# A change to a kernel

A Trainium2 kernel in raw Bass. Each change is traced through the code before it is run; then its result is given, and at the end why.

## The inputs

From the reference program:

~~~python
kernel_name = 'mk_perceiver_d4_seqx_r4_7a2e2a'
~~~

The reference program's inputs, by name, type and shape:

~~~text
x: float32 [8, 64, 256]
ctx_1024: float32 [8, 1601, 256]
mask_BxS2_if1: int32 [8, 1601]
L0_xattn_gamma_media: float32 [256]
L0_xattn_beta_media: float32 [256]
L0_xattn_gamma_lat: float32 [256]
L0_xattn_beta_lat: float32 [256]
L0_xattn_Wq: float32 [256, 1024]
L0_xattn_bq: float32 [1024]
L0_xattn_Wkv: float32 [256, 2048]
L0_xattn_bkv: float32 [2048]
L0_xattn_Wo: float32 [1024, 256]
L0_xattn_bo: float32 [256]
L0_attn_ln1_w: float32 [4, 256]
L0_attn_ln1_b: float32 [4, 256]
L0_attn_attn_w: float32 [4, 256, 768]
L0_attn_attn_b: float32 [4, 768]
L0_attn_aproj_w: float32 [4, 256, 256]
L0_attn_aproj_b: float32 [4, 256]
L0_attn_ln2_w: float32 [4, 256]
L0_attn_ln2_b: float32 [4, 256]
L0_attn_fc_w: float32 [4, 256, 1024]
L0_attn_fc_b: float32 [4, 1024]
L0_attn_mproj_w: float32 [4, 1024, 256]
L0_attn_mproj_b: float32 [4, 256]
L0_ffn_gate_w: float32 [256, 8]
L0_ffn_gate_b: float32 [8]
L0_ffn_sw1: float32 [1, 256, 512]
L0_ffn_sb1: float32 [1, 512]
L0_ffn_sw2: float32 [1, 256, 256]
L0_ffn_sb2: float32 [1, 256]
L0_ffn_rw1: float32 [8, 256, 512]
L0_ffn_rb1: float32 [8, 512]
L0_ffn_rw2: float32 [8, 256, 256]
L0_ffn_rb2: float32 [8, 256]
L1_xattn_Wq: float32 [256, 256]
L1_xattn_Wk: float32 [256, 256]
L1_xattn_Wv: float32 [256, 256]
L1_xattn_Wo: float32 [256, 256]
L1_attn_Wq: float32 [256, 256]
L1_attn_Wk: float32 [256, 64]
L1_attn_Wv: float32 [256, 64]
L1_attn_Wo: float32 [256, 256]
L1_ffn_router_kernel_DE: float32 [256, 8]
L1_ffn_kernel_gating_EDF: float32 [8, 256, 512]
L1_ffn_kernel_up_EDF: float32 [8, 256, 512]
L1_ffn_kernel_down_EFD: float32 [8, 512, 256]
L2_xattn_Wq: float32 [256, 256]
L2_xattn_Wo: float32 [256, 256]
L2_attn_Wq: float32 [256, 256]
L2_attn_Wk: float32 [256, 256]
L2_attn_Wv: float32 [256, 256]
L2_attn_Wff: float32 [256, 256]
L2_attn_bff: float32 [256]
L2_ffn_switch_w: float32 [256, 8]
L2_ffn_switch_b: float32 [8]
L2_ffn_w1: float32 [8, 256, 1024]
L2_ffn_b1: float32 [8, 1024]
L2_ffn_w2: float32 [8, 1024, 256]
L2_ffn_b2: float32 [8, 256]
L3_xattn_Wq: float32 [256, 256]
L3_xattn_bq: float32 [256]
L3_xattn_Wk: float32 [256, 256]
L3_xattn_bk: float32 [256]
L3_xattn_Wv: float32 [256, 256]
L3_xattn_bv: float32 [256]
L3_xattn_Wo: float32 [256, 256]
L3_xattn_bo: float32 [256]
L3_attn_Wd: float32 [2, 256, 64]
L3_attn_bd: float32 [2, 64]
L3_attn_Wi: float32 [2, 256, 64]
L3_attn_bi: float32 [2, 64]
L3_attn_A_log: float32 [2, 64]
L3_attn_Wo: float32 [2, 64, 256]
L3_attn_bo: float32 [2, 256]
L3_attn_Ws: float32 [2, 64, 256]
L3_attn_bs: float32 [2, 256]
L3_attn_gamma: float32 [256]
L3_attn_beta: float32 [256]
L3_ffn_rw: float32 [8, 256]
L3_ffn_rb: float32 [8]
L3_ffn_w1: float32 [8, 256, 1024]
L3_ffn_b1: float32 [8, 1024]
L3_ffn_w2: float32 [8, 1024, 256]
L3_ffn_b2: float32 [8, 256]
L3_ffn_sw1: float32 [256, 1024]
L3_ffn_sb1: float32 [1024]
L3_ffn_sw2: float32 [1024, 256]
L3_ffn_sb2: float32 [256]
~~~

## The kernel

This version passes the check below. Parts that the changes do not touch are left out, as marked.

~~~python
from contextlib import ExitStack
import numpy as np
import concourse.bass as bass
from concourse import mybir
F32 = mybir.dt.float32
F32R = mybir.dt.float32r
I32 = mybir.dt.int32
ALU = mybir.AluOpType
ACT = mybir.ActivationFunctionType
AX = mybir.AxisListType
ds = bass.ds
P = 128
B, S, D = 8, 64, 256
N = B * S
T = N // P
K2 = D // P
KEYS = 1601
FULL = KEYS // P
TAIL = KEYS - FULL * P
KT = FULL + 1
H0, DH0 = 8, 128
H = 16
HD = D // H
# ... lines 24 to 45 left out
def program(nc, A, out):
    with ExitStack() as ctx:
        def sb(name, shape, dt=F32):
            return ctx.enter_context(nc.sbuf_tensor(name, shape, dt))
        def sem(name):
            return ctx.enter_context(nc.semaphore(name))
# ... lines 52 to 76 left out
        wp = [sb(f"wp_{i}", [P, 4, K2, D]) for i in range(2)]
        SCRATCH = 30700
        scratch_at = nc.sbuf_base
        scratch = sb("scratch", [P, SCRATCH])
        ROUNDED_AT, ROUNDED = 3368, 26624
        rounded = nc.alloc_sbuf_tensor_at("rounded", [P, ROUNDED], F32R,
# ... lines 83 to 86 left out
        ps = ctx.enter_context(nc.psum_tensor("ps", [P, 8, CHUNK], F32))
# ... lines 88 to 98 left out
        def carve(*shapes, start=0, memory=scratch, ends=None):
            at, views = start, []
            for shape in shapes:
                n = int(np.prod(shape))
                v = memory[:, at:at + n]
                if len(shape) == 2:
                    v = v.rearrange("p (a b) -> p a b", a=shape[0])
                if len(shape) == 3:
                    v = v.rearrange("p (a b c) -> p a b c", a=shape[0], b=shape[1])
                views.append(v)
                at += n
            assert at <= (ROUNDED if memory is rounded else SCRATCH), at
            if ends is not None:
                ends.append(at)
            return views
        THREE = (("hi", "hi"), ("hi", "lo"), ("lo", "hi"))
        ident = const("ident")
        one_row = ones[0:1, :]
        def bank(i, w=CHUNK, p=P):
            return ps[0:p, i, 0:w]
# ... lines 119 to 124 left out
        wp_loaded = [sem("wp_loaded0"), sem("wp_loaded1")]
# ... lines 126 to 129 left out
        ctx_loaded = sem("ctx_loaded")
        latent_keys_loaded = sem("latent_keys_loaded")
        lw_loaded = sem("layer_weights_loaded")
        def ln_dve(dve, s, n, src, dst, scale=None, bias=None):
# ... lines 134 to 144 left out
            for t in range(T):
                dve.tensor_scalar(dst[:, t, :], src[:, t, :], ln_mv[:, t, 0:1], ln_rs[:, t:t + 1],
                                  ALU.subtract, ALU.mult).then_inc(ln_norm, 1)
# ... lines 148 to 178 left out
        def own(v):
            return v.bitcast(F32)
# ... lines 181 to 183 left out
        def ffn_pe(pe, loads, c, h0, hidden, b2row):
            nh = 8
            pe.wait_ge(ffn_w[0], 48 * loads)
# ... lines 187 to 214 left out
        class Moe:
            def __init__(self, name, experts, nh, func, glu, router, rbias, rule, b1, b2, m0, c0, h0, g0, loads0):
# ... lines 217 to 229 left out
                ends = []
# ... lines 231 to 261 left out
            def pe(self, pe, s):
# ... lines 263 to 304 left out
                for e in range(self.experts):
                    c, h, g, loads = self.counts(e)
# ... lines 307 to 329 left out
            def act_weights(self, act, e):
                c, h, g, loads = self.counts(e)
                act.wait_ge(ffn_w[e % 2], 48 * loads)
# ... lines 333 to 336 left out
            def dve_weights(self, dve, e):
                dve.wait_ge(self.w1_high, self.m0 + e + 1)
                dve.tensor_tensor(self.first_layer(e, "lo"), w1[e % 2][:, :, 0:self.width],
                                  own(self.first_layer(e, "hi")), ALU.subtract).then_inc(self.w1_split, 1)
                dve.wait_ge(self.w2_high, self.m0 + e + 1)
                dve.tensor_tensor(self.second_layer(e, "lo"), w2[e % 2][:, 0:self.nh, :],
                                  own(self.second_layer(e, "hi")), ALU.subtract).then_inc(self.w2_split, 1)
            def act(self, act, s):
                act.wait_ge(stage_done, s)
                act.activation(self.hT["hi"], hT[:, :, :], ACT.Copy).then_inc(self.x_high, 1)
# ... lines 347 to 352 left out
                for e in range(self.experts):
                    c, h, g, loads = self.counts(e)
# ... lines 355 to 373 left out
            def dve(self, dve, s):
                bc = lambda v: v.unsqueeze(2).to_broadcast([P, T, E])
                dve.wait_ge(stage_done, s)
                dve.wait_ge(self.x_high, self.o + 1)
                dve.tensor_tensor(self.hT["lo"], hT[:, :, :], own(self.hT["hi"]), ALU.subtract)\
# ... lines 379 to 384 left out
                dve.tensor_tensor(self.lg, logits, bc(self.mx), ALU.subtract).then_inc(self.shifted, 1)
# ... lines 386 to 423 left out
                if self.rule == "capacity":
# ... lines 425 to 434 left out
                    dve.tensor_scalar(self.mx[0:E, 0:1], t3[:, N - 1:N], float(CAP), None, ALU.min)
                    dve.wait_ge(self.kept_sum, 1)
                    dve.tensor_scalar(t4, bank(3, N, E), -1.0, 1.0, ALU.mult, ALU.add)
# ... lines 438 to 449 left out
                    dve.tensor_scalar(self.cwT[0:E + 1, :], bank(4, N, E + 1), const("rest9", E + 1), None, ALU.add)\
# ... lines 451 to 454 left out
                elif self.b2 is not None:
                    dve.wait_ge(self.cwT_psum, self.turns + 1)
                    dve.tensor_copy(self.cwT[0:nE, :], bank(1, N, nE)).then_inc(self.cwT_ready, 1)
# ... lines 458 to 464 left out
                for e in range(self.experts):
                    c, h, g, loads = self.counts(e)
                    for j in range(self.nh):
                        high, low = self.hid["hi"][:, j, :], self.hid["lo"][:, j, :]
# ... lines 469 to 482 left out
                        dve.tensor_tensor(low, full, own(high), ALU.subtract).then_inc(hid_ready, 1)
# ... lines 484 to 492 left out
        LNAMES = ("q_psum", "q_ready", "k_psum", "k_ready", "v_psum", "v_ready", "scores_psum", "shifted", "exp",
# ... lines 494 to 496 left out
        class Local:
            def __init__(self, order, slot, loads, scale, kvsrc=None, masked=False, bo=None):
                self.order, self.slot, self.loads, self.masked, self.bo = order, slot, loads, masked, bo
                (self.q_psum, self.q_ready, self.k_psum, self.k_ready, self.v_psum, self.v_ready, self.s_psum,
# ... lines 501 to 503 left out
                (self.src64, self.q, self.k, self.v, self.sm, self.pT, self.oT, self.mx, self.rs, self.rc, self.maskt,
                 self.keyrow, self.keyraw) = carve(
                    (K2, N), (K2, 2 * N), (K2, N), (4, N), (H // 2, N), (H // 2, N), (K2, N), (H // 2, B),
                    (H // 2, B), (H // 2, B), (N,), (N,), (N,))
                self.qbd = self.q.rearrange("p g (b h q) -> p g b h q", b=B, h=2)
                self.kvsrc = self.src64 if kvsrc is None else kvsrc
                self.scale = {HD ** -0.5: "head_scale", D ** -0.5: "model_scale"}[scale]
# ... lines 511 to 525 left out
            def pe_turn(self, pe, p):
                pe.wait_ge(self.normed, 8 * self.order + p + 1)
# ... lines 528 to 530 left out
            def pe_pv(self, pe, p):
                g, jj = p // 4, p % 4
                pe.wait_ge(self.pT_ready, 8 * self.order + max(p, 1) + 1)
                if p == 0:
                    pe.wait_ge(self.v_ready, 4 * self.order + 4)
# ... lines 536 to 545 left out
            def pe(self, pe, s):
                W, o = wp[self.slot], self.order
                pe.wait_ge(stage_done, s)
                pe.wait_ge(wp_loaded[self.slot], 64 * self.loads)
# ... lines 550 to 552 left out
                for g in range(K2):
                    for k in range(K2):
                        ins = pe.matmul(bank(g), W[:, 0, k, g * P:(g + 1) * P], hT[:, k, :], start=(k == 0),
                                        stop=(k == K2 - 1))
                    ins.then_inc(self.q_psum, 1)
                    if g == 0 and self.masked:
                        pe.wait_ge(latent_keys_loaded, 32)
                    for k in range(K2):
                        ins = pe.matmul(bank(2 + g), W[:, 1, k, g * P:(g + 1) * P], self.kvsrc[:, k, :],
                                        start=(k == 0), stop=(k == K2 - 1))
                    ins.then_inc(self.k_psum, 1)
                pe.wait_ge(self.q_ready, 2 * o + 2)
# ... lines 565 to 568 left out
                for i in range(4):
                    for k in range(K2):
                        ins = pe.matmul(ps[:, 4 + i // 2, (i % 2) * D:(i % 2 + 1) * D],
                                        self.kvsrc[:, k, i * P:(i + 1) * P], W[:, 2, k, :], start=(k == 0),
                                        stop=(k == K2 - 1))
                    if i % 2:
                        ins.then_inc(self.v_psum, 1)
# ... lines 576 to 584 left out
                for t in range(T):
# ... lines 586 to 588 left out
                    for k in range(K2):
                        pe.wait_ge(self.oT_ready, 4 * o + 2 * k + 2)
                        ins = pe.matmul(y, self.oT[:, k, t * P:(t + 1) * P], W[:, 3, k, :],
                                        start=(k == 0 and not self.bo), stop=(k == K2 - 1))
                    ins.then_inc(self.y_ps, 1)
            def act_turned(self, act, p):
                act.wait_ge(self.pT_psum, 8 * self.order + p + 1)
                act.activation(self.pT[:, p, :], bank(self.at(p)), ACT.Copy).then_inc(self.pT_ready, 1)
            def act(self, act, s):
                o = self.order
                act.wait_ge(stage_done, s)
                for g in range(K2):
                    act.wait_ge(self.q_psum, 2 * o + g + 1)
# ... lines 602 to 604 left out
                    ins.then_inc(self.q_ready, 1)
                act.wait_ge(self.v_zeroed, o + 1)
                for i in range(4):
                    if i % 2 == 0:
                        act.wait_ge(self.v_psum, 2 * o + i // 2 + 1)
                    act.activation(self.v[:, i, :].rearrange("p (a c d) -> p a c d", a=8, d=HD)[:, :, 0:4:3, :],
                                   ps[:, 4 + i // 2, (i % 2) * D:(i % 2 + 1) * D]
                                   .rearrange("p (a c d) -> p a c d", a=8, d=HD), ACT.Copy).then_inc(self.v_ready, 1)
# ... lines 613 to 625 left out
            def pool(self, pool, s):
                pool.wait_ge(stage_done, s)
                pool.memset(self.v, 0.0).then_inc(self.v_zeroed, 1)
                for p in range(8):
                    pool.wait_ge(self.recip, 8 * self.order + p + 1)
# ... lines 631 to 633 left out
            def dve_sums(self, dve, p):
                dve.wait_ge(self.expd, 8 * self.order + p + 1)
# ... lines 636 to 638 left out
            def dve(self, dve, s):
                o = self.order
# ... lines 641 to 652 left out
                for g in range(K2):
                    dve.wait_ge(self.k_psum, 2 * o + g + 1)
                    dve.tensor_copy(self.k[:, g, :], bank(2 + g)).then_inc(self.k_ready, 1)
                for p in range(8):
# ... lines 657 to 661 left out
                    dve.tensor_tensor(self.sm[:, p, :].rearrange("p (b k) -> p b k", b=B), scores,
                                      self.mx[:, p, :].unsqueeze(2).to_broadcast([P, B, S]), ALU.subtract)\
# ... lines 664 to 672 left out
        class Cross:
            WIDE = KEYS + 1
            VH = HD + 1
            WIDTHS = [CHUNK, CHUNK, CHUNK, KEYS - 3 * CHUNK]
            TILES = [P] * FULL + [TAIL]
            TURNS = [range(c, min(c + 4, KT)) for c in range(0, KT, 4)]
            EXPS = ((0, CHUNK), (CHUNK, 2 * CHUNK), (2 * CHUNK, KEYS))
# ... lines 680 to 712 stand in the diff
                    self.heads.append([groups[:, :, g, 0:HG * self.VH].rearrange("p t (h c) -> p t h c", c=self.VH)
                                       for g in range(K2)])
                flat = "p a b -> p (a b)"
                self.p = [w1[i].rearrange(flat)[:, 0:KEYS] for i in range(2)]
                self.pT = [w2[i].rearrange(flat)[:, 0:KT * P].rearrange("p (t r) -> p t r", t=KT) for i in range(2)]
                self.oT = hn[:, :, :].rearrange("p t d -> p (t d)").rearrange("p (k n) -> p k n", k=K2)
# ... lines 719 to 721 left out
            def U(self, b):
                return B * self.order + b
            def span(self, c, kind):
                w = self.WIDTHS[c]
                return c * CHUNK, (w + 1 if kind == "k" and c == 3 else w)
            def slots(self, b, j):
                k = (b, 1, j) if j < 4 else (b + 1, 0, j - 4)
                if self.shared:
                    return k, [(b, (3, 4, 5, 6, 7)[j]) if j < 5 else (b + 1, j - 5)]
                v = ([(b, 5), (b, 6)], [], [], [(b + 1, 0)], [(b + 1, 1)], [(b + 1, 2)], [(b + 1, 3)], [(b + 1, 4)])[j]
# ... lines 732 to 742 stand in the diff
            def pe_v(self, pe, b, i, into):
                if self.shared:
                    m, c = i // 4, i % 4
                    pe.wait_ge(self.k_lo, 8 * self.U(b) + i + 1)
                    pe.wait_ge(self.halves_ready, 1)
                    for a, kt in enumerate(self.TURNS[c]):
                        n = self.TILES[kt]
                        for quad in range(2):
                            ins = pe.matmul(ps[0:n, into, a * P + quad * 64:a * P + quad * 64 + 64],
                                            self.stacks[:, 2 * m + quad, kt * P:kt * P + n], self.halves,
# ... lines 753 to 765 stand in the diff
                for c in which:
                    if J:
                        pe.wait_ge(self.exp_done, 3 * J - 2 + min(c, 2))
                    if pair == 0:
                        pe.wait_ge(self.k_lo, 8 * self.U(b) + 4 * m + c + 1)
                        pe.wait_ge(self.qbd_ready, 2 * self.U(b) + m + 1)
                    a, w = self.span(c, "k")
                    quad, at = 2 * m + pair // 2, (pair % 2) * 2 * S
                    keys = self.stacks[:, quad, a:a + w]
                    pe.matmul(bank(c, w), self.q_all[:, quad, at:at + 2 * S], keys, start=True, stop=False)
                    pe.matmul(bank(c, w), self.q_low[:, quad, at:at + 2 * S], keys, start=False, stop=True)\
                        .then_inc(self.s_psum, 1)
            def pe_turn(self, pe, J, turns):
                for c in turns:
# ... lines 780 to 786 left out
                    for i, kt in enumerate(self.TURNS[c]):
# ... lines 788 to 791 left out
            def pe_pv(self, pe, b, j):
                J = self.nj * self.U(b) + j
                if j == 0 and self.U(b):
                    pe.wait_ge(self.rows_taken, self.U(b))
                pe.wait_ge(self.v_kept, self.nv(b) + (7 if not self.shared else 4 + 4 * (j // 4)))
                v, pT = self.v[b % 2], self.pT[J % 2]
                for kt in range(KT):
# ... lines 799 to 803 left out
                    for hh in range(2):
                        at, h = 32 * (2 * (kt % 2) + hh), 2 * j + hh
                        ins = pe.matmul(ps[at:at + 32, 6, j * S:(j + 1) * S],
                                        v[0:n, self.v_at(kt, h):self.v_at(kt, h) + 32],
                                        pT[0:n, kt, hh * S:(hh + 1) * S],
                                        start=(kt < 2), stop=(kt >= KT - 2))
                if j == self.nj - 1:
                    ins.then_inc(self.pv_psum, 1)
            def v_at(self, kt, h):
                return kt * self.VW + (h // HG) * self.VG + (h % HG) * self.VH
            def pe_rows(self, pe, b):
                pe.wait_ge(self.pv_copied, self.U(b) + 1)
                acc = self.acc.rearrange("p (g j q) -> p g j q", g=K2, j=4)
                for i, name in enumerate(("sel_rows", "sel_sums")):
# ... lines 818 to 821 left out
            def pe(self, pe, s):
                W = wp[self.slot]
                pe.wait_ge(stage_done, s)
                pe.wait_ge(wp_loaded[self.slot], 64 * self.loads)
                for quad in range(4):
                    for half in range(2):
                        for k in range(K2):
                            ins = pe.matmul(ps[64 * half:64 * half + 64, quad, :],
# ... lines 830 to 836 stand in the diff
                    pe.wait_ge(self.k_lo, 8 * self.U(0) + i + 1)
                    self.pe_v(pe, 0, i, 4 + i)
                pe.wait_ge(self.v_kept, self.nv(0) + 2)
                if not self.shared:
                    self.pe_v(pe, 0, 4, 5)
                    pe.wait_ge(self.v_kept, self.nv(0) + 4)
                pe.wait_ge(self.q_ready, 4 * self.order + 4)
                for b in range(B):
                    u = self.U(b)
                    for j in range(self.nj):
# ... lines 847 to 857 left out
                        if k[0] < B:
                            pe.wait_ge(self.k_lo, 8 * self.U(k[0]) + 4 * k[1] + k[2])
# ... lines 860 to 862 left out
                        for vb, i in v:
                            if vb < B:
                                pe.wait_ge(self.v_kept, self.nv(vb) + i)
# ... lines 866 to 869 left out
                last = self.nj * self.U(B)
# ... lines 871 to 873 left out
                pe.wait_ge(self.oT_final, self.order + 1)
                for t in range(T):
                    if self.biased:
                        pe.matmul(bank(t, D), one_row, row("bo3"), start=True, stop=False)
                    for k in range(K2):
                        ins = pe.matmul(bank(t, D), self.oT[:, k, t * P:(t + 1) * P], W[:, 3, k, :],
                                        start=(k == 0 and not self.biased), stop=(k == K2 - 1))
                    ins.then_inc(self.y_ps, 1)
# ... lines 882 to 898 stand in the diff
                quads = slice(2 * m, 2 * m + 2)
                shape = [P, 2, 4, S]
                q = own(self.q["hi"])[:, quads, b * S:(b + 1) * S].unsqueeze(2).to_broadcast(shape)
                pool.tensor_tensor(self.q_all[:, quads, :].rearrange("p a (h q) -> p a h q", h=4), q,
                                   const("head_of4").unsqueeze(1).unsqueeze(3).to_broadcast(shape), ALU.mult)
                for i in range(2):
                    quad = 2 * m + i
                    q = own(self.q["lo"])[:, quad, b * S:(b + 1) * S].unsqueeze(1).to_broadcast([P, 4, S])
                    ins = pool.tensor_tensor(self.q_low[:, quad, :].rearrange("p (h q) -> p h q", h=4), q,
                                             const(("head_of4_top", "head_of4_end")[i]).unsqueeze(2)
                                             .to_broadcast([P, 4, S]), ALU.mult)
                ins.then_inc(self.qbd_ready, 1)
            def pool(self, pool, s):
                pool.wait_ge(stage_done, s)
                for v, heads in zip(self.v, self.heads):
                    pool.memset(v, 0.0)
                    pool.drain()
                    for group in heads:
                        pool.memset(group[:, :, :, HD], 1.0)
# ... lines 918 to 933 stand in the diff
                a, w = self.span(c, "k")
                act.wait_ge(self.k_psum, 8 * self.U(b) + 4 * m + c + 1)
                for half in range(2):
                    rows_ = slice(64 * half, 64 * half + 64)
                    o, i = self.stacks[rows_, 2 * m + half, a:a + w], ps[rows_, at, 0:w]
                    if self.biased:
# ... lines 940 to 946 left out
            def act_v(self, act, b, i, at):
                act.wait_ge(self.v_psum, self.nv(b) + i + 1)
                act.wait_ge(self.v_ones, self.order + 1)
                if self.shared:
                    m, tiles = i // 4, self.TURNS[i % 4]
                    n = self.TILES[tiles[0]]
                    ins = act.activation(self.heads[b % 2][m][0:n, tiles[0]:tiles[-1] + 1, :, 0:HD],
                                         bank(at, len(tiles) * P, n).rearrange("p (t h d) -> p t h d", h=HG, d=HD),
                                         ACT.Copy)
                else:
                    tiles = range(2 * i, min(2 * i + 2, KT))
                    n = self.TILES[tiles[0]]
                    every = self.v[b % 2][:, 0:KT * self.VW].rearrange("p (t h c) -> p t h c", t=KT, c=self.VH)
                    ins = act.activation(every[0:n, tiles[0]:tiles[-1] + 1, :, 0:HD],
                                         bank(at, len(tiles) * D, n).rearrange("p (t h d) -> p t h d", h=H, d=HD),
# ... lines 962 to 972 left out
            def act_exp(self, act, J, g):
                a, z = self.EXPS[g]
                act.wait_ge(self.max_ready, J + 1)
                act.activation(self.p[J % 2][:, a:z], ps[:, 0:4, :].rearrange("p a b -> p (a b)")[:, a:z], ACT.Exp,
                               bias=self.st[:, J % 2:J % 2 + 1]).then_inc(self.exp_done, 1)
            def act_rows(self, act, b):
                act.wait_ge(self.pv_psum, self.U(b) + 1)
                act.activation(self.acc, bank(6), ACT.Copy).then_inc(self.pv_copied, 1)
            def act(self, act, s):
# ... lines 982 to 984 left out
                for i in range(3 if self.shared else 5):
                    self.act_v(act, 0, i, (4, 5, 6, 7, 5)[i])
                for b in range(B):
                    for j in range(self.nj):
                        k, v = self.slots(b, j)
                        J = self.nj * self.U(b) + j
# ... lines 991 to 996 left out
                        self.act_exp(act, J, 2)
                        for vb, i in v:
                            if vb < B:
                                self.act_v(act, vb, i, 5)
                        if j == 0 and b:
# ... lines 1002 to 1012 stand in the diff
                for half in range(2):
                    rows_, other = slice(64 * half, 64 * half + 64), slice(64 - 64 * half, 128 - 64 * half)
                    high = own(self.stacks)[rows_, 2 * m + half, a:a + w]
                    o, i = self.stacks[other, 2 * m + half, a:a + w], ps[rows_, at, 0:w]
                    if self.biased:
                        ins = dve.scalar_tensor_tensor(out=o, in0=i, scalar=cols[rows_, self.bk(m)], in1=high,
                                                       op0=ALU.add, op1=ALU.subtract)
                    else:
                        ins = dve.tensor_tensor(o, i, high, ALU.subtract)
                ins.then_inc(self.k_lo, 1)
            def dve_max(self, dve, J):
                part = self.st[:, 4 + 4 * (J % 2):8 + 4 * (J % 2)]
# ... lines 1025 to 1028 left out
                dve.tensor_reduce(self.st[:, J % 2:J % 2 + 1], part, AX.X, ALU.max, negate=True)\
# ... lines 1030 to 1034 left out
            def dve_rows(self, dve, b):
                dve.wait_ge(self.rows_psum, self.U(b) + 1)
                dve.reciprocal(self.rden, bank(6)[:, 2 * S:4 * S])
                dve.drain()
                dve.tensor_tensor(self.oT[:, :, b * S:(b + 1) * S],
                                  bank(6)[:, 0:2 * S].rearrange("p (g q) -> p g q", g=K2),
# ... lines 1041 to 1048 stand in the diff
                    if self.biased:
                        dve.tensor_scalar(qf, bank(quad), col("bq3_quads", quad), HD ** -0.5, ALU.add, ALU.mult)
                    else:
                        dve.tensor_scalar(qf, bank(quad), HD ** -0.5, None, ALU.mult)
                    dve.drain()
                    dve.tensor_copy(self.q["hi"][:, quad, :], qf)
                    dve.drain()
                    dve.tensor_tensor(self.q["lo"][:, quad, :], qf, own(self.q["hi"])[:, quad, :], ALU.subtract)\
                        .then_inc(self.q_ready, 1)
                    dve.drain()
                    self.dve_k(dve, 0, 0, quad, 4 + quad)
                for b in range(B):
                    for j in range(self.nj):
                        k, v = self.slots(b, j)
                        J = self.nj * self.U(b) + j
# ... lines 1064 to 1071 stand in the diff
                        if k[0] < B:
                            self.dve_k(dve, *k, 7)
                for c in (2, 3):
                    self.dve_turn(dve, self.nj * self.U(B) - 1, c)
                self.dve_rows(dve, B - 1)
                dve.drain()
# ... lines 1078 to 1081 left out
                for t in range(T):
                    dve.wait_ge(self.y_ps, 4 * self.order + t + 1)
                    dve.tensor_tensor(x[:, t, :], bank(t, D), x[:, t, :], ALU.add)
                dve.drain().then_inc(stage_done, 1)
        class First:
            KEYS_ALL = KEYS + S
            WIDE = KEYS + S + 1
            TILES = [P] * FULL + [TAIL, S]
            TURNS = [range(c, min(c + 4, KT + 1)) for c in range(0, KT + 1, 4)]
            GROUPS = [range(c, min(c + 4, KT)) for c in range(0, KT, 4)]
            WIDTHS = [CHUNK, CHUNK, CHUNK, KEYS + S - 3 * CHUNK]
            EXPS = ((0, CHUNK), (CHUNK, 2 * CHUNK), (2 * CHUNK, KEYS + S))
            def __init__(self):
                self.nj = H0 // 2
                names = ("q_psum", "q_kept", "qp_psum", "qp_copied", "q_split", "var", "std", "norm", "gained",
                         "x_psum", "x_high", "x_low", "rows_psum", "rows_kept", "latents", "affine", "s_psum",
                         "max_ready", "exp_done", "pT_psum", "pT_by_act", "pT_by_dve", "o_psum", "o_taken", "u_psum",
                         "u_kept", "heads_psum", "heads_by_act", "heads_by_dve", "y_psum", "pads")
                (self.q_psum, self.q_kept, self.qp_psum, self.qp_copied, self.q_split, self.var, self.std, self.norm,
                 self.gained, self.x_psum, self.x_hi, self.x_lo, self.rows_psum, self.rows_kept, self.latents,
# ... lines 1102 to 1104 left out
                self.loaded = [sem(f"x0_ctx_loaded{g}") for g in range(4)]
                W = self.WIDE
                (self.p0, self.p1) = carve((W,), (W,))
                self.p = (self.p0, self.p1)
                ends = []
                xs = carve((K2, W), (K2, W), (K2, W), (K2, W), memory=rounded, ends=ends)
                self.xT = ({"hi": xs[0], "lo": xs[1]}, {"hi": xs[2], "lo": xs[3]})
                at = ROUNDED_AT + ends[0]
                x_at = [ROUNDED_AT, ROUNDED_AT + 2 * K2 * W]
                m_at = [at + i * (KT + 1) * D for i in range(3)]
                (m0, m1, m2, self.pT, self.g_row, self.st) = carve(
                    (KT + 1, D), (KT + 1, D), (KT + 1, D), (KT + 1, P), (D,), (64,), start=at)
                self.m = (m0, m1, m2)
                (self.wq,) = carve((K2, 1024), start=m_at[1])
                (self.wkT,) = carve((8, D), start=m_at[2])
                (self.qT,) = carve((H0, N), start=x_at[1])
                self.oT = self.qT
                self.wv, self.wo = carve((K2, 1024), (8, D), start=x_at[0])
                self.qp = w_all[:, 0:K2 * H0 * N].rearrange("p (k h n) -> p k h n", k=K2, h=H0)
                half = K2 * H0 * S
                part = lambda i: wp_rounded[:, i * half:(i + 1) * half].rearrange("p (k n) -> p k n", k=K2)
                self.q = ({"hi": part(0), "lo": part(1)}, {"hi": part(2), "lo": part(3)})
                self.rows = x0
                self.o = hn
            def sp(self, sp, ctx_rows):
# ... lines 1130 to 1133 left out
                for b in range(1, B):
                    if b == 1:
                        sp.wait_ge(self.q_psum, H0)
# ... lines 1137 to 1144 left out
            def sp_ctx(self, sp, ctx_rows, b):
                m = self.m[b % 3]
                for g in range(3):
                    if b:
                        sp.wait_ge(self.loaded[g], 16 * b)
                    sp.dma_start(m[:, 4 * g:4 * g + 4, :],
                                 ctx_rows[b, g * CHUNK:(g + 1) * CHUNK, :].rearrange("(t p) d -> p t d", p=P))\
                        .then_inc(self.loaded[g], 16)
                if b:
                    sp.wait_ge(self.loaded[3], 16 * b)
                sp.dma_start(m[0:TAIL, FULL, :], ctx_rows[b, FULL * P:KEYS, :]).then_inc(self.loaded[3], 16)
            def pool_pads(self, pool, i):
                for part in ("hi", "lo"):
                    pool.memset(own(self.xT[i][part])[:, :, self.WIDE - 1], 0.0)
                pool.drain().then_inc(self.pads, 1)
            def pool(self, pool):
                self.pool_pads(pool, 0)
                pool.wait_ge(self.affine, 16)
                for b in range(B):
                    m = self.m[b % 3]
                    for g, tiles in enumerate(self.GROUPS):
# ... lines 1166 to 1177 left out
                    high, low = (self.q[b % 2][i].rearrange("p k (h q) -> p (k h) q", q=S) for i in ("hi", "lo"))
                    pool.tensor_copy(high, src)
                    pool.drain()
                    pool.tensor_tensor(low, src, own(high), ALU.subtract).then_inc(self.q_split, 1)
            def pe_x(self, pe, b, i, into):
                g, f = i // 2, i % 2
                pe.wait_ge(self.gained, 4 * b + g + 1)
                for a, kt in enumerate(self.GROUPS[g]):
                    n = self.TILES[kt]
                    ins = pe.transpose(ps[:, into, a * P:a * P + n], self.m[b % 3][0:n, kt, f * P:(f + 1) * P],
                                       ident[0:n, 0:n])
                ins.then_inc(self.x_psum, 1)
            def pe_slice7(self, pe, b, i):
                pe.wait_ge(self.x_lo, 8 * b + i)
# ... lines 1192 to 1194 left out
            def pe_u(self, pe, b, f, into=7):
                pe.wait_ge(self.o_taken, self.nj * (b + 1))
                for j in range(self.nj):
                    ins = pe.transpose(ps[:, into, j * P:(j + 1) * P], self.o[:, j, f * P:(f + 1) * P], ident)
                ins.then_inc(self.u_psum, 1)
            def pe_scores(self, pe, b, j, c):
# ... lines 1201 to 1203 left out
                if j == 0:
                    if c == 0:
                        pe.wait_ge(self.q_split, b + 1)
                    pe.wait_ge(self.x_lo, 8 * b + 2 * c + 2)
# ... lines 1208 to 1210 left out
                for n, (i, x_) in enumerate(THREE):
                    for k in range(K2):
                        ins = pe.matmul(bank(c, w), self.q[b % 2][i][:, k, 2 * j * S:(2 * j + 2) * S],
                                        self.xT[b % 2][x_][:, k, a:a + w], start=(n == 0 and k == 0),
                                        stop=(n == 2 and k == K2 - 1))
                ins.then_inc(self.s_psum, 1)
            def pe_turn(self, pe, J, c):
# ... lines 1218 to 1220 left out
                for i, kt in enumerate(self.TURNS[c]):
                    n, a = self.TILES[kt], (kt * P if kt < KT else KEYS)
                    ins = pe.transpose(ps[0:n, 4 + c % 2, i * P:(i + 1) * P], self.p[J % 2][:, a:a + n], ident)
                ins.then_inc(self.pT_psum, 1)
            def pe_pv(self, pe, J):
# ... lines 1226 to 1228 left out
                for kt in range(KT + 1):
# ... lines 1230 to 1233 left out
                    ins = pe.matmul(bank(6, D), self.pT[0:n, kt, :], self.m[b % 3][0:n, kt, :], start=(kt == 0),
                                    stop=(kt == KT))
                ins.then_inc(self.o_psum, 1)
            def pe(self, pe, s):
                pe.wait_ge(stage_done, s)
                pe.wait_ge(x0_loaded, 32)
                for h in range(H0 + 1):
                    if h < H0:
# ... lines 1242 to 1246 left out
                        ins.then_inc(self.q_psum, 1)
# ... lines 1248 to 1254 left out
                    if h >= 5:
                        for f in range(K2):
                            if h > 5:
                                pe.wait_ge(self.x_lo, 2 * (h - 6) + f + 1)
# ... lines 1259 to 1309 left out
            def act_x(self, act, b, i, at):
# ... lines 1311 to 1313 left out
                act.activation(self.xT[b % 2]["hi"][:, f, a:a + w], bank(at, w), ACT.Copy).then_inc(self.x_hi, 1)
# ... lines 1315 to 1320 left out
            def act_exp(self, act, J):
# ... lines 1322 to 1324 left out
                for g, (a, z) in enumerate(self.EXPS):
                    act.activation(self.p[q][:, a:z], flat[:, a:z], ACT.Exp, bias=self.st[:, q:q + 1],
                                   accum_out=self.st[:, 4 + 3 * q + g:5 + 3 * q + g]).then_inc(self.exp_done, 1)
# ... lines 1328 to 1376 left out
            def dve_stats(self, dve, b, g):
                m, tiles = self.m[b % 3], self.GROUPS[g]
                dve.wait_ge(self.loaded[g], 16 * (b + 1))
# ... lines 1380 to 1400 left out
            def dve_x(self, dve, b, i, at):
                g, f = i // 2, i % 2
                a, w = g * CHUNK, min(CHUNK, KEYS - g * CHUNK)
                dve.wait_ge(self.x_hi, 8 * b + i + 1)
                dve.tensor_tensor(self.xT[b % 2]["lo"][:, f, a:a + w], bank(at, w),
                                  own(self.xT[b % 2]["hi"])[:, f, a:a + w], ALU.subtract).then_inc(self.x_lo, 1)
# ... lines 1407 to 1447 left out
            def dve(self, dve, s):
# ... lines 1449 to 1451 left out
                for h in range(H0):
                    if 1 <= h <= 4:
                        self.dve_norm(dve, 0, h - 1)
                    dve.wait_ge(self.q_psum, h + 1)
# ... lines 1456 to 1689 left out
        class Scan:
            NS = 64
            def __init__(self):
                (self.loaded, self.z_psum, self.l_ready, self.d_ready, self.decay_ready, self.hs_ready, self.y_ps,
                 self.hid_next, self.out_psum, self.asp) = (
                    sem(f"scan_{n}") for n in ("loaded", "z_psum", "log_ready", "delta_ready", "decay_ready",
# ... lines 1696 to 1699 left out
            def sp(self, sp, s):
                sp.wait_ge(stage_done, s)
                for l in range(2):
                    for i, name in enumerate(("Wd", "Wi")):
                        a = (2 * l + i) * K2
                        sp.dma_start(self.win[:, a:a + K2, :], A[name][l, :, :].rearrange("(k p) n -> p k n", p=P))\
                            .then_inc(self.loaded, 16)
                    for i, name in enumerate(("Wos", "Wss")):
                        sp.dma_start(self.wout[0:self.NS, 2 * l + i, :], A[name][l, :, :]).then_inc(self.loaded, 16)
                sp.dma_start(self.small[0:self.NS, :], A["scan_small"]).then_inc(self.loaded, 16)
            def pe(self, pe, s):
                ns = self.NS
                pe.wait_ge(stage_done, s)
                pe.wait_ge(self.loaded, 16 * 9)
# ... lines 1714 to 1736 left out
            def act(self, act, s):
                ns = self.NS
                act.wait_ge(stage_done, s)
                act.wait_ge(self.loaded, 16 * 9)
# ... lines 1741 to 1820 left out
        def _(sp):
# ... lines 1822 to 1830 left out
            def attention_weights(slot, names):
                for i, name in enumerate(names):
                    dst = wp[slot][:, i, :, :]
                    sp.dma_start(dst, A[name].rearrange("(k p) n -> p k n", p=P)).then_inc(wp_loaded[slot], 16)
# ... lines 1835 to 1990 left out
    I = {k: np.asarray(v) for k, v in inputs.items()}
# ... lines 1992 to 2048 left out
~~~

## The check

Each version is built for the chip and then run in the instruction-level simulator with its race detector on. The run must end, and the outputs must be finite and agree with the reference within bounds. A version can fail by a data race, a semaphore race, a deadlock, NaN or inf, wrong values, a read of memory that it has not written, or a refusal by the build. The simulator fills memory that was never written with NaN and refuses most reads of bytes that still belong to an earlier tile.

## Change 1, to the kernel above

~~~diff
--- before.py
+++ after.py
@@ -680,33 +680,30 @@
             def __init__(self, order, slot, loads, biased, shared):
                 self.order, self.slot, self.loads, self.biased, self.shared = order, slot, loads, biased, shared
                 self.nj = H // 2
-                names = ("weights_split", "q_psum", "q_split", "q_blocks", "ctx_loaded", "x_high", "x_low", "k_psum",
+                names = ("q_psum", "q_split", "q_blocks", "ctx_loaded0", "ctx_loaded1", "k_psum",
                          "k_high", "k_low", "v_psum", "v_kept", "s_psum", "max_ready", "exp_done", "pT_psum",
                          "pT_by_act", "pT_by_dve", "pv_psum", "pv_copied", "rows_psum", "rows_taken", "oT_final",
                          "y_psum", "v_ones", "halves_ready")
                 if not XSEM:
                     XSEM.update({n: sem("cross_" + n) for n in names})
-                (self.w_ready, self.q_psum, self.q_ready, self.qbd_ready, self.loaded, self.x_hi, self.x_lo,
+                (self.q_psum, self.q_ready, self.qbd_ready, load0, load1,
                  self.k_psum, self.k_hi, self.k_lo, self.v_psum, self.v_kept, self.s_psum, self.max_ready,
                  self.exp_done, self.pT_psum, self.pT_act, self.pT_dve, self.pv_psum, self.pv_copied,
                  self.rows_psum, self.rows_taken, self.oT_final, self.y_ps, self.v_ones, self.halves_ready) = (XSEM[n] for n in names)
+                self.loaded = (load0, load1)
                 W = self.WIDE
                 self.VG = HG * self.VH + (HD - 1 if shared else 0)
                 self.VW = 2 * self.VG
-                nw = K2 if shared else 2 * K2
                 ends = []
-                self.ctx, self.st = carve((K2, W), (64,), ends=ends)
+                ctx0, self.st = carve((K2, W), (64,), ends=ends)
                 assert ends[0] <= ROUNDED_AT, ends
                 ends = []
-                (xlo, xhi, self.stacks, self.q_low, qhi, qlo, whi, wlo,
-                 self.halves) = carve(
-                    (K2, W), (K2, W), (4, W), (4, 4 * S), (4, N), (4, N), (nw, D), (nw, D), (2 * 2 * HD,),
-                    memory=rounded, ends=ends)
+                (self.stacks, self.q_low, qhi, qlo, self.halves) = carve(
+                    (4, W), (4, 4 * S), (4, N), (4, N), (2 * 2 * HD,), memory=rounded, ends=ends)
                 self.q_all = hT_rounded[:, :].rearrange("p (a n) -> p a n", a=4)
-                self.xT = {"hi": xhi, "lo": xlo}
                 self.q = {"hi": qhi, "lo": qlo}
-                self.w = {"hi": whi, "lo": wlo}
-                self.v = carve((KT * self.VW + HD,), (KT * self.VW + HD,), start=ROUNDED_AT + ends[0])
+                *self.v, ctx1 = carve((KT * self.VW + HD,), (KT * self.VW + HD,), (K2, W), start=ROUNDED_AT + ends[0])
+                self.ctx = (ctx0, ctx1)
                 self.heads = []
                 for v in self.v:
                     groups = v[:, 0:KT * self.VW].rearrange("p (t g w) -> p t g w", t=KT, g=K2)
@@ -732,11 +729,10 @@
                 return k, v
             def pe_k(self, pe, b, m, c, into):
                 a, w = self.span(c, "k")
-                pe.wait_ge(self.x_lo, 4 * self.U(b) + c + 1)
-                for n, (i, x_) in enumerate(THREE):
-                    for k in range(K2):
-                        ins = pe.matmul(bank(into, w), self.w[i][:, k, m * P:(m + 1) * P], self.xT[x_][:, k, a:a + w],
-                                        start=(n == 0 and k == 0), stop=(n == 2 and k == K2 - 1))
+                pe.wait_ge(self.loaded[b % 2], 32 * (self.U(b) // 2) + 32)
+                for k in range(K2):
+                    ins = pe.matmul(bank(into, w), wp[self.slot][:, 1, k, m * P:(m + 1) * P],
+                                    self.ctx[b % 2][:, k, a:a + w], start=(k == 0), stop=(k == K2 - 1))
                 ins.then_inc(self.k_psum, 1)
             def nv(self, b):
                 return 8 * b if self.shared else 8 * B + 7 * b
@@ -753,13 +749,13 @@
                                             start=True, stop=True)
                     ins.then_inc(self.v_psum, 1)
                     return
+                pe.wait_ge(self.loaded[b % 2], 32 * (self.U(b) // 2) + 32)
                 for kt in range(2 * i, min(2 * i + 2, KT)):
                     n = self.TILES[kt]
-                    for q, (x_, j) in enumerate(THREE):
-                        for k in range(K2):
-                            ins = pe.matmul(ps[0:n, into, (kt % 2) * D:(kt % 2 + 1) * D],
-                                            self.xT[x_][:, k, kt * P:kt * P + n], self.w[j][:, K2 + k, :],
-                                            start=(q == 0 and k == 0), stop=(q == 2 and k == K2 - 1))
+                    for k in range(K2):
+                        ins = pe.matmul(ps[0:n, into, (kt % 2) * D:(kt % 2 + 1) * D],
+                                        self.ctx[b % 2][:, k, kt * P:kt * P + n], wp[self.slot][:, 2, k, :],
+                                        start=(k == 0), stop=(k == K2 - 1))
                 ins.then_inc(self.v_psum, 1)
             def pe_scores(self, pe, b, j, which):
                 J, m, pair = self.nj * self.U(b) + j, j // 4, j % 4
@@ -830,7 +826,6 @@
                                             W[:, 0, k, quad * 64:(quad + 1) * 64], hT[:, k, :],
                                             start=(k == 0), stop=(k == K2 - 1))
                     ins.then_inc(self.q_psum, 1)
-                pe.wait_ge(self.w_ready, self.order + 1)
                 for c in range(4):
                     self.pe_k(pe, 0, 0, c, 4 + c)
                 for i in range(3 if self.shared else 4):
@@ -882,17 +877,13 @@
             def sp(self, sp, s, ctxT):
                 sp.wait_ge(stage_done, s)
                 for b in range(B):
-                    if self.U(b):
-                        sp.wait_ge(self.x_lo, 4 * self.U(b))
+                    if b >= 2:
+                        sp.wait_ge(self.k_psum, 8 * self.U(b - 1))
+                        if not self.shared:
+                            sp.wait_ge(self.v_psum, self.nv(b - 1))
                     for k in range(K2):
-                        sp.dma_start(self.ctx[:, k, :], ctxT[b, k * P:(k + 1) * P, :]).then_inc(self.loaded, 16)
-            def pool_x(self, pool, b):
-                pool.wait_ge(self.loaded, 32 * self.U(b) + 32)
-                for c in range(4):
-                    if b:
-                        pool.wait_ge(self.k_psum, 8 * self.U(b - 1) + 4 + c + 1)
-                    a, w = self.span(c, "k")
-                    pool.tensor_copy(self.xT["hi"][:, :, a:a + w], self.ctx[:, :, a:a + w]).then_inc(self.x_hi, 1)
+                        sp.dma_start(self.ctx[b % 2][:, k, :], ctxT[b, k * P:(k + 1) * P, :])\
+                            .then_inc(self.loaded[b % 2], 16)
             def pool_q(self, pool, b, m):
                 if b:
                     pool.wait_ge(self.s_psum, 4 * (self.nj * self.U(b - 1) + 4 * m + 4))
@@ -918,16 +909,8 @@
                 pool.drain().then_inc(self.v_ones, 1)
                 if self.shared:
                     pool.tensor_copy(self.halves, const("fold")).then_inc(self.halves_ready, 1)
-                pool.wait_ge(wp_loaded[self.slot], 64 * self.loads)
-                kv = wp[self.slot][:, 1:2 if self.shared else 3, :, :].rearrange("p a k n -> p (a k) n")
-                pool.tensor_copy(self.w["hi"], kv)
-                pool.drain()
-                pool.tensor_tensor(self.w["lo"], kv, own(self.w["hi"]), ALU.subtract).then_inc(self.w_ready, 1)
-                self.pool_x(pool, 0)
                 pool.wait_ge(self.q_ready, 4 * self.order + 4)
                 for b in range(B):
-                    if b:
-                        self.pool_x(pool, b)
                     for m in range(K2):
                         self.pool_q(pool, b, m)
             def act_k(self, act, b, m, c, at):
@@ -1002,11 +985,6 @@
                             self.act_rows(act, b - 1)
                 self.act_turn(act, self.nj * self.U(B) - 1)
                 self.act_rows(act, B - 1)
-            def dve_x(self, dve, b, c):
-                a, w = self.span(c, "k")
-                dve.wait_ge(self.x_hi, 4 * self.U(b) + c + 1)
-                dve.tensor_tensor(self.xT["lo"][:, :, a:a + w], self.ctx[:, :, a:a + w],
-                                  own(self.xT["hi"])[:, :, a:a + w], ALU.subtract).then_inc(self.x_lo, 1)
             def dve_k(self, dve, b, m, c, at):
                 a, w = self.span(c, "k")
                 dve.wait_ge(self.k_hi, 8 * self.U(b) + 4 * m + c + 1)
@@ -1041,8 +1019,6 @@
                                   self.rden.rearrange("p (g q) -> p g q", g=K2), ALU.mult).then_inc(self.rows_taken, 1)
             def dve(self, dve, s):
                 dve.wait_ge(stage_done, s)
-                for c in range(4):
-                    self.dve_x(dve, 0, c)
                 for quad in range(4):
                     dve.wait_ge(self.q_psum, 4 * self.order + quad + 1)
                     qf = self.acc
@@ -1064,8 +1040,6 @@
                         self.dve_max(dve, J)
                         if j == 1 and b:
                             self.dve_rows(dve, b - 1)
-                        if 1 <= j <= 4 and b + 1 < B:
-                            self.dve_x(dve, b + 1, j - 1)
                         if b or j:
                             for c in (2, 3):
                                 self.dve_turn(dve, J - 1, c)
~~~

### Trace

1. The diff, hunk by hunk.
 - Init: drops `weights_split`, `x_high`, `x_low`; splits `ctx_loaded` into two semaphores. Drops `xhi`, `xlo`, `whi`, `wlo`; adds `ctx1` behind the two `v` buffers.
 - `pe_k`: one fp32 product from `wp[slot][:, 1]` and `ctx[b % 2]`, gated by `loaded[b % 2]`.
 - `pe_v`, unshared branch: same, with `wp[slot][:, 2]`.
 - `pe`: the `w_ready` wait goes.
 - `sp`: from b = 2 waits on `k_psum`, and on `v_psum` if unshared; DMAs into `ctx[b % 2]`.
 - `pool`: weight split and `pool_x` go, with waits on `wp_loaded`, `loaded`, `k_psum`.
 - `dve_x` and both calls go, with the wait on `x_hi`.

2. Unpacking. `names` holds 5 entries before `k_psum` (q_psum, q_split, q_blocks, ctx_loaded0, ctx_loaded1), then k_psum to max_ready (7), exp_done to pv_copied (6), rows_psum to halves_ready (6): 24. The target has 5 + 7 + 6 + 6 = 24 in the same order. `*self.v, ctx1` makes a list of two flat views, and `ctx1` gets the `(K2, W)` view. Names and shapes agree.

3. Space, in fp32 words, with W = 1602. ctx0 3204 + st 64 = 3268, below 3368, so the assertion holds. Rounded: stacks 6408, q_low 1024, q hi and lo 4096, halves 64, total 11592. The `v` buffers start at 3368 + 11592 = 14960. With HG = 8 (16 heads in two groups), shared VG = 136 + 15 = 151, VW = 302, one buffer 13*302 + 16 = 3942. Two end at 22844 and ctx1 ends at 26048, under 30700. Unshared buffers are smaller. ctx1 overlaps none of the views printed for this stage.

4. Operands. `wp` is declared F32 and both ctx views come from `scratch`, F32, so neither product mixes F32 with F32R. K outputs are 512 wide, or 66 for c = 3: one bank. V outputs are n rows by 256 columns at half (kt % 2) of the bank. The two V groups run one after the other, the first closed before the second starts, so the second clearing `has_written` bits leaves finished data, as the Trainium skill's PSUM page states (bits are cleared, not data). For kt = 12 only, n = 65. Legal.

5. Does the pad column hold data? The K chunk 3 reads ctx columns 1536 to 1601. The DMA destination `self.ctx[b % 2][:, k, :]` is all 1602 columns of each row block, the same extent as before, now for both buffers. Column 1601 of ctx1 is therefore written by its own DMA before `loaded[1]` reaches its count.

6. Load counts. U(b) = 8*order + b. Order 0: b = 0 waits loaded0 >= 32; b = 1 waits loaded1 >= 32; b = 2 waits loaded0 >= 64; b = 7 has U//2 = 3 and waits loaded1 >= 128. Each buffer gets four batches of two DMAs, 32 each: 128. Order 1, b = 0: U = 8, waits 160 = 128 + 32. b = 7: 15//2 = 7, waits 256 = 8*32. Every threshold is a full batch.

7. Can increments of two batches mix on one semaphore? The Trainium skill's DMA page warns that a count can be filled by a later DMA's early completions when two in flight share a semaphore. Batch b = 2 uses loaded0 again. Before it, `sp.wait_ge(self.k_psum, 8 * self.U(1))` = 8 requires all eight K groups of b = 0, each behind loaded0 >= 32. Batch b = 1 is on the other semaphore. The two DMAs inside a batch are only waited for together. Unshared, the late V waits of b = 0 also use loaded0, but the v_psum wait stands behind them. Mixing is excluded.

8. Overwriting a ctx buffer. For b = 2 the last K reader of ctx0 is (0, 1, 3), which brings k_psum to 8. For b = 7 the wait is 8*U(6) = 48 in order 0, all K of b = 5. Unshared V: nv(b - 1) = 64 + 7*(b - 1). Shared gives 8*8 = 64 increments, and unshared gives ceil(13/2) = 7 per b. At b = 2 the wait is 71, exactly all V of b = 0; at b = 7 it is 106, all V through b = 5. The shared V reads stacks, not ctx, so it needs no extra wait. Increments sit on the last matmul, and the Trainium skill's TensorE page has matmuls finish in order.

9. Does the load cycle stall? K (b, 1, j) runs in j = 0..3 and K (b+1, 0, ·) in j = 4..7. V (b, 5), (b, 6) come with j = 0. So K and V of b = 0 are complete by j = 3 of b = 0, which lets batch 2 go; it is first needed at j = 4 of b = 1. Batch 7 needs b = 5 complete and is used in b = 6. Batches 0 and 1 need only `stage_done`. No cycle.

10. Weight reads. `pe` waits `wp_loaded[self.slot]` at 64*loads before Q and before all pe_k, so removing `w_ready` leaves the weights ordered. Is `wp[slot]` overwritten now that K and V read it until late? The final product still reads `W[:, 3, k, :]` after `oT_final`, later than all K and V products. The lines issuing the next load of this slot are left out; nothing printed shows a reload before stage end.

11. Did the removed waits guard something else? K PSUM bank 7: the printed `k_lo` wait at 8*U + 4m + c requires the previous chunk's low half kept before the next pe_k. In the preamble K uses 4..7, Q uses 0..3, and V waits `k_lo` i + 1. Stacks are written by ACT after `k_psum`, hence after earlier score matmuls on the in-order PE; DVE follows `k_hi`. These do not lean on `x_lo`.

12. Pool's first `pool_q` writes q_all, which aliases hT. It follows `q_ready` 4*order + 4, which follows every `q_psum`, so the Q products have read hT. For later b, `s_psum` covers q_all and q_low. `halves_ready` remains. On Pool the neighbours now are the halves copy and pool_q, on different buffers.

13. DVE neighbours. The first operation is now `tensor_scalar` into acc after q_psum; its drains remain. Between `dve_rows` or `dve_max` and the turn copies, the removed subtraction carried no value they use. `dve_rows` keeps its drain before reading rden.

14. At the start of order 1, the DMA into ctx0 and ctx1 and Pool's memset of `v` follow `stage_done`, as the other scratch writes do. SP reaches later commands earlier than before, since its last wait is now K of b = 5; those commands are left out, while the printed stage loaders start with their own `stage_done` wait.

15. Values: K and V come from direct fp32 products in place of the three-term split, so precision should not drop. The riskiest new access is the DMA of batch b over `ctx[b % 2]` while TensorE may still read batch b - 2; the `k_psum` and `v_psum` waits close it with exact counts. Remaining doubt is only in lines left out. The forecast is a pass.

Verdict before the run: it passes the check (chance of passing: 88 in 100).

### Result

The version passed the check. It also gave the right result on a Trainium2 chip.

## Why change 1 passed

A near version failed with a data race:

~~~text
RaceCondition: Single-core race (core 0)
READ(scratch) without proper synchronization with prior op WRITE(scratch) that updates cross_ctx_loaded1 to 144, but this READ only waited on cross_ctx_loaded1 >= 128. The prior op is SDMA packets on HWDGE queue of SP (qSPDynamicHW) engines 0,1,2,3,4,5,6,7,8,9,10,11,12,13,14,15 (#184 on engine 0).
Prior Instruction I-340 :  SP DMACopy out=[dt.float32@scratch_set+22064:[[30700, 128], [1, 1602]]] in=[dt.float32@in_ctxT_set+410112:[[1602, 128], [1, 1602]]] queue=qSPDynamicHW mode=Copy oob_is_err=True cce_op=AluOpType.bypass single_packet=False ant_dge_precooked=True  update:S[cross_ctx_loaded1]+=16
[cut]
~~~

From that version to this one:

~~~diff
--- before.py
+++ after.py
@@ -750,4 +750,5 @@
                     ins.then_inc(self.v_psum, 1)
                     return
+                pe.wait_ge(self.loaded[b % 2], 32 * (self.U(b) // 2) + 32)
                 for kt in range(2 * i, min(2 * i + 2, KT)):
                     n = self.TILES[kt]
~~~

The easiest place to break is the first V product of a batch in the unshared pass. `slots` gives V `(b + 1, 0)` at j = 3, while K `(b + 1, 0, 0)` comes only at j = 4. V is therefore the first reader of the new context, so the wait in `pe_k` comes too late to cover it. The line in `pe_v`, `pe.wait_ge(self.loaded[b % 2], 32 * (self.U(b) // 2) + 32)`, covers it.

The near version lacks only that line. Its message names a DMA that raises `cross_ctx_loaded1` to 144, into scratch offset 22064, from source offset 410112 = 256 * 1602, which is b = 1. The offset is ctx1 with unshared sizes: 14960 + 2 * 3552 = 22064. In order 1, U(1) = 9 and the proper wait is 32 * 4 + 32 = 160. The reader had only 128, left from the shared pass's b = 7. The reader is likely V (1, 0) at j = 3 of b = 0; the message cuts its name. The rule comes from the message and from the Trainium skill's DMA page: only the full increment says that the data has landed.

Reuse of a buffer is held by the `k_psum` and `v_psum` waits in `sp`.

The trace in hindsight. Steps 6 to 8 carried the pass: full-batch load thresholds and the release counts, 71 and 106 for unshared V, recount correctly. Step 6 did not single out V as the first reader.

Step 9 is false for the unshared pass: "it is first needed at j = 4 of b = 1". V (2, 0) needs it at j = 3. The cycle still does not close, since K (0, 1, 3) and V (0, 6) are issued in b = 0.

Step 14 is false there too: "its last wait is now K of b = 5". The `v_psum` wait at 106 follows it.

Steps 10 and 14 left later loads open, and step 12 rested on the unprinted aliasing of hT; the simulator pass settles these for the checker, and the chip gave the right result.

To carry over. When a conversion stage between a DMA and TensorE is removed, find the first reader of each batch in the software-pipelined order, for each variant of the pass, and check that this reader itself waits for the full load count.
